# A change to a kernel

A Trainium2 kernel in raw Bass. Each change is traced through the code before it is run; then its result is given, and at the end why.

## The inputs

From the reference program:

~~~python
kernel_name = 'mk_lm_tower_d2_tok_ids512_r4_e5d470'
~~~

The reference program's inputs, by name, type and shape:

~~~text
x: int32 [128, 128]
L0_tok_conv_w: float32 [128, 8000, 3]
L0_attn_Wq: float32 [128, 128]
L0_attn_Wk: float32 [128, 128]
L0_attn_Wv: float32 [128, 128]
L0_attn_gn_weight: float32 [128]
L0_attn_gn_bias: float32 [128]
L0_ffn_gate_w: float32 [128, 8]
L0_ffn_gate_b: float32 [8]
L0_ffn_w1: float32 [8, 128, 512]
L0_ffn_b1: float32 [8, 512]
L0_ffn_w2: float32 [8, 512, 128]
L0_ffn_b2: float32 [8, 128]
L1_attn_wq: complex64 [8, 16, 16]
L1_attn_wk: complex64 [8, 16, 16]
L1_attn_wv: complex64 [8, 16, 16]
L1_attn_w1: complex64 [128, 128]
L1_attn_w2: complex64 [128, 128]
L1_attn_gn_scale: float32 [128]
L1_attn_gn_bias: float32 [128]
L1_ffn_gfc1_w: float32 [128, 128]
L1_ffn_gfc1_b: float32 [128]
L1_ffn_gfc2_w: float32 [8, 128]
L1_ffn_gfc2_b: float32 [8]
L1_ffn_W1: float32 [512, 128]
L1_ffn_b1: float32 [512]
L1_ffn_W2: float32 [128, 512]
L1_ffn_b2: float32 [128]
L1_ffn_ln_g: float32 [128]
L1_ffn_ln_b: float32 [128]
L1_ffn_tv_W1: float32 [8, 512, 128]
L1_ffn_tv_b1: float32 [8, 512]
L1_ffn_tv_W2: float32 [8, 128, 512]
L1_ffn_tv_b2: float32 [8, 128]
L1_ffn_tv_ln_g: float32 [8, 128]
L1_ffn_tv_ln_b: float32 [8, 128]
~~~

## The kernel

This version passes the check below. Parts that the changes do not touch are left out, as marked.

~~~python
from contextlib import ExitStack
import numpy as np
import concourse.bass as bass
from concourse import mybir
ALU = mybir.AluOpType
ACT = mybir.ActivationFunctionType
AX = mybir.AxisListType
F32 = mybir.dt.float32
I32 = mybir.dt.int32
U32 = mybir.dt.uint32
P = 128
T = 128
D = 128
NB = 128
GB = 4
GT = GB * T
NG = NB // GB
# ... lines 18 to 46 left out
def run_groups(eng, step, tail=2):
    for n in range(HEAD):
        step(Group(n, n % 2, n // 2), "first" if n == 0 else "middle")
    with eng.Fori(0, (NG - HEAD - tail) // 2) as j:
        step(Group(j * 2 + HEAD, 0, j + HEAD // 2), "middle")
        step(Group(j * 2 + HEAD + 1, 1, j + HEAD // 2), "middle")
    for n in range(NG - tail, NG):
        step(Group(n, n % 2, n // 2), {NG - 1: "last", NG - 2: "last but one"}.get(n, "near the end"))
def over(ap, shape):
    return ap.to_broadcast(shape)
def retention_phase(nc, h_all, w_all, pos_all, counts, sent_d, ids_d, table_d, wq_d, wqs_d, wkkv_d,
                    gn_w_d, gn_b_d, tabs_d, tabs_c_d, gate_w_d, gate_c_d):
    with ExitStack() as ctx:
        def sb(name, shape, dt=F32):
            return ctx.enter_context(nc.sbuf_tensor("a_" + name, shape, dt))
        def sem(name):
            return ctx.enter_context(nc.semaphore("a_" + name))
        ps = [ctx.enter_context(nc.psum_tensor(f"a_bank{i}", [P, 512], F32)) for i in range(8)]
# ... lines 65 to 109 left out
        taken = sb("taken", [P, GB + 1, E])
        spot = sb("place", [P, GB, E])
        stats = sb("stats", [P, GB, 6])
        xT = sb("xT", [P, 2, GT])
        kx = sb("kx", [P, GB, D])
        ksum = sb("ksum", [P, GB * HEADS])
        kcen = sb("kcen", [P, GB, D])
        ksq = sb("ksq", [P, GB, D])
        kvs = sb("kvs", [P, GB * HEADS])
        kstd = sb("kstd", [P, GB * HEADS])
        krs = sb("krs", [P, GB * HEADS])
        kn = sb("kn", [P, GB, D])
        qa = sb("qa", [P, GT])
        qb = sb("qb", [P, GT])
        qx = sb("qx", [P, GT])
        qsig = sb("qsig", [P, GT])
        qeo = sb("qeo", [P, 2, GB, 2, T])
        kT = sb("kT", [P, 2, GB, T])
        vpad = sb("vpad", [P, 2, GB, HEADS // 2, 4, DH])
        masked = sb("masked", [P, 4, 2, 2, T])
        ids_loaded = sem("ids_loaded")
        loaded = sem("loaded")
        consts = sem("consts")
        ids_ready = sem("ids_ready")
        tok_made = sem("tok_made")
        h_ready = sem("h_ready")
        stats_ready = sem("stats_ready")
        mv_ready = sem("mv_ready")
        std_ready = sem("std_ready")
        rstd_ready = sem("rstd_ready")
        xn_ready = sem("xn_ready")
        x_turned = sem("x_turned")
        xT_ready = sem("xT_ready")
        k_full = sem("k_full")
        krot_ready = sem("krot_ready")
        v_ready = sem("v_ready")
        kx_ready = sem("kx_ready")
        ksum_ready = sem("ksum_ready")
        kcen_ready = sem("kcen_ready")
        ksq_ready = sem("ksq_ready")
        kvs_ready = sem("kvs_ready")
        kstd_ready = sem("kstd_ready")
        krs_ready = sem("krs_ready")
        kn_ready = sem("kn_ready")
        k_turned = sem("k_turned")
        kT_ready = sem("kT_ready")
        q_full = sem("q_full")
        qrot_ready = sem("qrot_ready")
        qx_ready = sem("qx_ready")
        qsig_ready = sem("qsig_ready")
        q_ready = sem("q_ready")
        scored = sem("scored")
        mask_done = sem("mask_done")
        pv_done = sem("pv_done")
        outT_ready = sem("outT_ready")
        out_turned = sem("out_turned")
        fin_done = sem("fin_done")
        mid_stats = sem("mid_stats")
        mid_mv = sem("mid_mv")
        mid_std = sem("mid_std")
        mid_rstd = sem("mid_rstd")
        mid_shift = sem("mid_shift")
        shift_ready = sem("shift_ready")
        mid_xn = sem("mid_xn")
        mid_turned = sem("mid_turned")
        mid_xT = sem("mid_xT")
        gated = sem("gated")
        lg_ready = sem("lg_ready")
        top_ready = sem("top_ready")
        index_ready = sem("index_ready")
        chosen_step = sem("chosen_step")
        counted = sem("counted")
        ranked = sem("ranked")
        place_step = sem("place_step")
        placed = sem("placed")
        kept = sem("kept")
        pos_kept = sem("pos_kept")
        weights_step = sem("weights_step")
        gathered = [sem("gathered0"), sem("gathered1")]
        scattered = [sem("scattered0"), sem("scattered1")]
# ... lines 190 to 196 stand in the diff
            sp.dma_start(tabs_c[:], tabs_c_d).then_inc(loaded, 16)
            sp.dma_start(tabs[:], tabs_d).then_inc(loaded, 16)
            sp.dma_start(wkkv[:], wkkv_d).then_inc(loaded, 16)
            sp.dma_start(wq[:], wq_d).then_inc(loaded, 16)
            sp.dma_start(wqs[:], wqs_d).then_inc(loaded, 16)
            sp.dma_start(gn_w[:], gn_w_d).then_inc(loaded, 16)
            sp.dma_start(gn_b[:], gn_b_d).then_inc(loaded, 16)
            sp.dma_start(gate_w[:], gate_w_d).then_inc(loaded, 16)
            sp.dma_start(gate_c[:], gate_c_d).then_inc(loaded, 16)
        @block.gpsimd
        def _(pool):
            def take_ids(g):
                if g.is_past(2):
                    pool.wait_ge(h_ready, g.n - 1)
                pool.tensor_copy(cur_ids[:, g.par * GB:(g.par + 1) * GB],
                                 ids[:, bass.ds(g.n * GB, GB)]).then_inc(ids_ready, 1)
            def gather(g):
                p = g.par
                for b in range(GB):
                    pool.indirect_dma_start(
                        out=rows[:, p, b, :], out_offset=None, in_=table_d,
                        in_offset=bass.IndirectOffsetOnAxis(ap=cur_ids[:, p * GB + b:p * GB + b + 1], axis=0),
                    ).then_inc(gathered[p], 16)
            def scatter(g):
                pool.wait_ge(placed, g.n + 1)
                pool.tensor_copy(pos_all[:, bass.ds(g.n * GB, GB), :], pos_cur[:, g.par, :, :]).then_inc(pos_kept, 1)
                for b in range(GB):
                    for k in range(2):
                        pool.indirect_dma_start(
                            out=sent_d, out_offset=bass.IndirectOffsetOnAxis(
                                ap=pos_cur[:, g.par, b, k:k + 1], axis=0),
                            in_=xn_mid[:, g.par, b, :], in_offset=None).then_inc(scattered[g.par], 16)
            def k_sum(g):
                pool.wait_ge(krot_ready, g.n * GB + GB)
                if g.is_past(1):
                    pool.wait_ge(kcen_ready, g.n)
                pool.tensor_tensor(kx[:], k_parts[:, :, 0:D], k_parts[:, :, D:2 * D], ALU.add).then_inc(kx_ready, 1)
            def q_sum(g):
                pool.wait_ge(qrot_ready, g.n * 2 + 2)
                if g.is_past(1):
                    pool.wait_ge(q_ready, g.n)
                pool.tensor_tensor(qx[:], qa[:], qb[:], ALU.add).then_inc(qx_ready, 1)
            pool.wait_ge(ids_loaded, 16)
            g0, g1 = Group(0, 0, 0), Group(1, 1, 0)
            take_ids(g0)
            take_ids(g1)
            pool.wait_ge(ids_ready, 2)
            gather(g0)
            gather(g1)
            q_sum(g0)
            k_sum(g0)
            for n in (2, 3):
                g = Group(n, n % 2, n // 2)
                take_ids(g)
                pool.wait_ge(ids_ready, n + 1)
                gather(g)
            def step(g, place):
                if place != "last":
                    q_sum(g.after())
                    k_sum(g.after())
                fetched = g.after().after().after().after() if place in ("first", "middle") else None
                if fetched:
                    take_ids(fetched)
                    pool.wait_ge(ids_ready, fetched.n + 1)
                if g.is_past(3):
                    scatter(g.before().before().before())
                if fetched:
                    gather(fetched)
            run_groups(pool, step, tail=4)
            for n in range(NG - 3, NG):
# ... lines 267 to 272 stand in the diff
                pe.wait_ge(gathered[g.par], g.turn * (16 * GB) + 16 * GB)
                if g.is_past(1):
                    pe.wait_ge(xT_ready, g.n)
                nc.tensor.matmul(x_bank[:], shift_dn, rows[:, g.par, :, 0:D], start=True, stop=False)
                nc.tensor.matmul(x_bank[:], shift_up, rows[:, g.par, :, 2 * D:3 * D],
                                 start=False, stop=True).then_inc(tok_made, 1)
            def turn_x(g):
                pe.wait_ge(xn_ready, g.n + 1)
                for b in range(GB):
                    m = nc.tensor.transpose(x_bank[:, b * T:(b + 1) * T], xn[:, b, :], ident)
                m.then_inc(x_turned, 1)
            def q_proj(g, i):
                if i == 0:
                    pe.wait_ge(xT_ready, g.n + 1)
                    if g.is_past(1):
                        pe.wait_ge(kT_ready, g.n)
                elif g.is_past(1):
                    pe.wait_ge(v_ready, g.n * GB)
                nc.tensor.matmul(k_bank[i][:], (wq, wqs)[i][:], xT[:, g.par, :], start=True,
                                 stop=True).then_inc(q_full, 1)
            def kkv(g, b):
                if b < 2:
                    pe.wait_ge(qrot_ready, g.n * 2 + (b + 1))
                else:
                    pe.wait_ge(v_ready, g.n * GB + (b - 1))
                nc.tensor.matmul(k_bank[b % 2][:, 0:3 * D], xT[:, g.par, b * T:(b + 1) * T], wkkv[:],
                                 start=True, stop=True).then_inc(k_full, 1)
            def turn_k(g):
                pe.wait_ge(kn_ready, g.n + 1)
                pe.wait_ge(v_ready, g.n * GB + 3)
                for b in range(GB):
                    m = nc.tensor.transpose(k_bank[0][:, b * T:(b + 1) * T], kn[:, b, :], ident)
                m.then_inc(k_turned, 1)
            def scores(g, u):
                bp, r = u // 4, u % 4
                if u == 0:
                    pe.wait_ge(q_ready, g.n + 1)
                    pe.wait_ge(kT_ready, g.n + 1)
                if u >= 3 or g.is_past(1):
                    pe.wait_ge(mask_done, g.n * 8 + (bank_user(u) + 1))
                rr = slice(32 * r, 32 * r + 32)
                for i in range(2):
                    b = 2 * bp + i
                    m = nc.tensor.matmul(score_bank[u % 3][:, i * 256:(i + 1) * 256], kT[rr, g.par, b, :],
                                         qeo[rr, g.par, b, :, :], start=True, stop=True)
                m.then_inc(scored, 1)
            def pv(g, u):
                bp, r = u // 4, u % 4
                if u == 0:
                    pe.wait_ge(v_ready, g.n * GB + GB)
                    if g.is_past(1):
                        pe.wait_ge(outT_ready, g.n)
                pe.wait_ge(mask_done, g.n * 8 + (u + 1))
                for i in range(2):
                    b = 2 * bp + i
                    for a in range(2):
                        m = nc.tensor.matmul(
                            out_bank[32 * r:32 * r + 32, b * T:(b + 1) * T],
                            vpad[:, g.par, b, r, 2 * a:2 * a + 2, :], masked[:, u % 4, i, a, :],
                            start=(a == 0), stop=(a == 1))
                m.then_inc(pv_done, 1)
            def turn_mid(g):
                pe.wait_ge(mid_xn, g.n + 1)
                if isinstance(g.n, int) and g.n == NG - 1:
                    pe.wait_ge(placed, NG - 1)
                else:
                    pe.wait_ge(fin_done, g.n + 2)
                for b in range(GB):
                    m = nc.tensor.transpose(route_bank[:, b * T:(b + 1) * T], xn_mid[:, g.par, b, :], ident)
                m.then_inc(mid_turned, 1)
            def gate(g):
                pe.wait_ge(mid_xT, g.n + 1)
                for b in range(GB):
                    m = nc.tensor.matmul(route_bank[:, b * E:(b + 1) * E], xT_mid[:, b * T:(b + 1) * T],
                                         gate_w[:], start=True, stop=True)
                m.then_inc(gated, 1)
            def turn_out(g):
                pe.wait_ge(outT_ready, g.n + 1)
                if g.is_past(2):
                    pe.wait_ge(placed, g.n - 1)
# ... lines 353 to 363 left out
            def step(g, place):
# ... lines 365 to 408 left out
                if place == "last":
# ... lines 410 to 415 left out
                    pe.wait_ge(placed, NG)
# ... lines 417 to 431 left out
        @block.scalar
# ... lines 433 to 546 left out
        @block.vector
        def _(dve):
# ... lines 549 to 671 left out
            def place_tokens(g):
# ... lines 673 to 682 left out
                if g.is_past(2):
                    dve.wait_ge(pos_kept, g.n - 1)
                    dve.wait_ge(scattered[g.par], g.turn * (2 * GB * 16))
                v.tensor_copy(pos_cur[:, g.par, :, :], pos_f[:]).then_inc(placed, 1)
            def step(g, place):
# ... lines 688 to 757 left out
                if place == "last":
# ... lines 759 to 772 left out
                    dve.wait_ge(fin_done, NG)
                    mid_ln_stats(g)
                    dve.wait_ge(mid_stats, NG)
# ... lines 776 to 779 left out
                    dve.wait_ge(ranked, NG + 1)
# ... lines 781 to 797 left out
            q_silu(g0)
            k_center(g0)
            k_var(g0)
            k_scale(g0)
            h_sum(g1)
            dve.wait_ge(h_ready, 2)
            ln_stats(g1)
            dve.wait_ge(stats_ready, 2)
            mean_var(g1)
            ln_scale(g1)
            run_groups(dve, step)
            dve.wait_ge(kept, NG)
            largest = top_all[:, :, 0:1]
            v.tensor_tensor(lg_all[:], lg_all[:], over(largest, [P, NB, E]), ALU.subtract).then_inc(weights_step, 1)
            v.tensor_tensor(top_all[:, :, 1], top_all[:, :, 1], top_all[:, :, 0], ALU.subtract).then_inc(weights_step, 1)
            dve.wait_ge(weights_step, 4)
            v.tensor_reduce(exp_sum[:], lg_all[:], AX.X, ALU.add).then_inc(weights_step, 1)
            dve.wait_ge(weights_step, 5)
            v.reciprocal(exp_sum[:], exp_sum[:]).then_inc(weights_step, 1)
            dve.wait_ge(weights_step, 6)
            v.scalar_tensor_tensor(out=share[:], in0=top_all[:, :, 1], scalar=-1.0, in1=exp_sum[:],
                                   op0=ALU.add, op1=ALU.mult).then_inc(weights_step, 1)
def experts_phase(nc, pos_all, counts, sent_d, done_d, pack_d, slot_d, ident_d):
    with ExitStack() as ctx:
        def sb(name, shape, dt=F32):
            return ctx.enter_context(nc.sbuf_tensor("b_" + name, shape, dt))
        def sem(name):
            return ctx.enter_context(nc.semaphore("b_" + name))
        J = TILE // P
        C = FF // P
        x_bank, *y_bank = (ctx.enter_context(nc.psum_tensor(f"b_bank{i}", [P, 512], F32)) for i in range(3))
        h_bank = [ctx.enter_context(nc.psum_tensor(f"b_hbank{i}", [P, 512], F32)) for i in range(C)]
        ident = sb("ident", [P, P])
        slot_no = sb("slot_no", [P, SLOTS])
        counts_up = sb("counts_up", [P, E], I32)
        tiles_i = sb("tiles_i", [P, E], I32)
        tiles = sb("tiles", [P, E])
        ends = sb("ends", [P, E + 1])
        behind = sb("behind", [P, SLOTS, E])
        before = sb("before", [P, SLOTS, E])
        expert_f = sb("expert_f", [P, SLOTS])
        start_f = sb("start_f", [P, SLOTS])
        within = sb("within", [P, SLOTS])
        row_a = sb("row_a", [P, SLOTS])
        slot_row = sb("slot_row", [P, SLOTS], I32)
        slot_expert = sb("slot_expert", [P, SLOTS], I32)
        list_end_i = sb("list_end_i", [P, E], I32)
        pos_f = sb("pos_f", [P, 2, NB, 2])
        moved = sb("moved", [P, NB, 2])
        fewer = sb("fewer", [P, E])
        zeros = sb("zeros", [P, J, D])
        x = sb("x", [P, 2, J, D])
        w = sb("w", [P, 2, B2])
        b2 = sb("b2", [P, 2, D])
        xT = sb("xT", [P, TILE])
        hT = sb("hT", [P, C, TILE])
        y = sb("y", [P, 2, J, D])
        loaded = sem("loaded")
        zeroed = sem("zeroed")
        ends_ready = sem("ends_ready")
        table_step = sem("table_step")
        place_step = sem("place_step")
        padded = sem("padded")
        x_loaded = [sem("x_loaded0"), sem("x_loaded1")]
        w_loaded = [sem("w_loaded0"), sem("w_loaded1")]
        b2_loaded = [sem("b2_loaded0"), sem("b2_loaded1")]
        x_turned = sem("x_turned")
        xT_ready = sem("xT_ready")
        h_full = sem("h_full")
        h_act = sem("h_act")
        h_dve = sem("h_dve")
        y_full = sem("y_full")
        y_ready = sem("y_ready")
        stored = [sem("stored0"), sem("stored1")]
        TABLE = 20
        def run_slots(eng, step):
            step(Group(0, 0, 0), "first")
            step(Group(1, 1, 0), "middle")
            with eng.Fori(0, (SLOTS - 3) // 2) as j:
                step(Group(j * 2 + 2, 0, j + 1), "middle")
# ... lines 878 to 884 stand in the diff
            sp.dma_start(slot_no[:], slot_d).then_inc(loaded, 16)
            sp.wait_ge(zeroed, 1)
            for i in range(E - 1):
                sp.dma_start(sent_d[E * LIST + i * TILE:E * LIST + (i + 1) * TILE, :]
                             .rearrange("(p j) d -> p j d", j=J), zeros[:]).then_inc(padded, 16)
            sp.wait_ge(table_step, TABLE)
            sp.wait_ge(ends_ready, 1)
            for e in range(E // 2):
                end = sp.value_load(list_end_i[0:1, e:e + 1], min_val=0, max_val=E * LIST - TILE)
                sp.dma_start(sent_d[bass.ds(end, TILE), :].rearrange("(p j) d -> p j d", j=J),
                             zeros[:]).then_inc(padded, 16)
            sp.wait_ge(padded, 16 * (2 * E - 1))
            def load(s, place):
                p = s.par
                sp.wait_ge(table_step, TABLE)
                if s.is_past(2):
                    sp.wait_ge(x_turned, s.n - 1)
                row = sp.value_load(slot_row[0:1, bass.ds(s.n, 1)], min_val=0, max_val=E * LIST + (E - 2) * TILE)
                sp.dma_start(x[:, p, :, :], sent_d[bass.ds(row, TILE), :]
                             .rearrange("(p j) d -> p j d", j=J)).then_inc(x_loaded[p], 16)
                sp.wait_ge(table_step, TABLE)
                if s.is_past(2):
                    sp.wait_ge(y_full, s.n - 1)
                e = sp.value_load(slot_expert[0:1, bass.ds(s.n, 1)], min_val=0, max_val=E - 1)
                sp.dma_start(w[:, p, :], pack_d[bass.ds(e, 1), :, 0:B2]
                             .rearrange("o p f -> p (o f)")).then_inc(w_loaded[p], 16)
                if s.is_past(2):
                    sp.wait_ge(y_ready, s.n - 1)
                sp.dma_start(b2[:, p, :], pack_d[bass.ds(e, 1), :, B2:PACK]
                             .rearrange("o p f -> p (o f)")).then_inc(b2_loaded[p], 16)
            run_slots(sp, load)
        @block.gpsimd
        def _(pool):
            pool.memset(zeros[:], 0.0).then_inc(zeroed, 1)
            steps = 0
            def then(ins):
                nonlocal steps
                steps += 1
                ins.then_inc(place_step, 1)
                pool.wait_ge(place_step, steps)
            pool.wait_ge(table_step, TABLE)
            then(pool.tensor_copy(pos_f[:, 0, :, :], pos_all[:]))
            then(pool.tensor_scalar(fewer[:], tiles[:], float(TILE), float(-LIST), ALU.mult, ALU.add))
            then(pool.tensor_copy(pos_f[:, 1, :, :], pos_f[:, 0, :, :]))
            for e in range(1, E):
                then(pool.tensor_scalar(moved[:], pos_f[:, 0, :, :], float(e * LIST), fewer[:, e - 1:e],
                                        ALU.is_ge, ALU.mult))
                then(pool.tensor_tensor(pos_f[:, 1, :, :], pos_f[:, 1, :, :], moved[:], ALU.add))
            then(pool.tensor_copy(pos_all[:], pos_f[:, 1, :, :]))
            def store(s, place):
                pool.wait_ge(y_ready, s.n + 1)
                pool.dma_start(done_d[bass.ds(s.n * TILE, TILE), :].rearrange("(p j) d -> p j d", j=J),
                               y[:, s.par, :, :]).then_inc(stored[s.par], 16)
            run_slots(pool, store)
            pool.wait_ge(stored[0], 16 * ((SLOTS + 1) // 2))
            pool.wait_ge(stored[1], 16 * (SLOTS // 2))
        @block.tensor
        def _(pe):
            def turn_x(s):
                pe.wait_ge(x_loaded[s.par], s.turn * 16 + 16)
                if s.is_past(1):
                    pe.wait_ge(xT_ready, s.n)
                for j in range(J):
                    m = nc.tensor.transpose(x_bank[:, j * P:(j + 1) * P], x[:, s.par, j, :], ident[:])
                m.then_inc(x_turned, 1)
            def up(s):
                pe.wait_ge(w_loaded[s.par], s.turn * 16 + 16)
                pe.wait_ge(xT_ready, s.n + 1)
                for c in range(C):
                    if s.is_past(1):
                        pe.wait_ge(h_act if c % 2 == 0 else h_dve, s.n * 2 - 1 + c // 2)
                    nc.tensor.matmul(h_bank[c][:], w[:, s.par, c * P:(c + 1) * P], xT[:],
                                     start=True, stop=True).then_inc(h_full, 1)
            def down(s):
                if s.is_past(2):
                    pe.wait_ge(y_ready, s.n - 1)
                for c in range(C):
                    pe.wait_ge(h_act if c % 2 == 0 else h_dve, s.n * 2 + 1 + c // 2)
                    for j in range(J):
                        m = nc.tensor.matmul(y_bank[s.par][:, j * D:(j + 1) * D], hT[:, c, j * P:(j + 1) * P],
# ... lines 965 to 975 left out
        @block.scalar
# ... lines 977 to 1002 left out
        @block.vector
# ... lines 1004 to 1056 left out
def complex_retention_phase(nc, h_all, w_all, pos_all, done_d, wqk_d, wv_d, w1_d, w2_d, gn_d, decay_d, k_decay_d,
                            q_decay_d, blocks_d, ident_d, tv, tv_d, tv_loaded):
    with ExitStack() as ctx:
        def sb(name, shape, dt=F32):
            return ctx.enter_context(nc.sbuf_tensor("c_" + name, shape, dt))
        def sem(name):
            return ctx.enter_context(nc.semaphore("c_" + name))
        ps = [ctx.enter_context(nc.psum_tensor(f"c_bank{i}", [P, 512], F32)) for i in range(8)]
        score_bank, z_bank, post_bank, work = ps[0:4], ps[4], ps[5], ps[6:8]
        wqk = sb("wqk", [P, 4, D])
        bilinear = sb("bilinear", [P, 2, D])
        wv = sb("wv", [P, 2, D])
        wv_sum = sb("wv_sum", [P, 2 * HEADS])
        w1 = sb("w1", [P, D])
        w2 = sb("w2", [P, D])
        w2_bias = sb("w2_bias", [P, D])
        gn = sb("gn", [P, 2])
        decay = sb("decay", [P, 4, L])
        k_decay = sb("k_decay", [P, D])
        q_decay = sb("q_decay", [P, L])
        blocks = sb("blocks", [P, 34])
        ident = sb("ident", [P, P])
        eps = sb("eps", [P, 1])
        pair_mask, of_head = blocks[:, 0:32], (blocks[:, 32:33], blocks[:, 33:34])
        cur_pos = sb("cur_pos", [P, 2, GB, 2], U32)
        rows = sb("rows", [P, 2, GB, 2, D])
        first_in = sb("first_in", [P, GB, D])
        stats = sb("stats", [P, GB, 6])
        mv = sb("mv", [P, GB, 2])
        std = sb("std", [P, GB])
        rstd = sb("rstd", [P, GB])
        shift = sb("shift", [P, GB])
        xn = sb("xn", [P, 2, GB, D])
        xT = sb("xT", [P, 2, GT])
        x_heads = sb("x_heads", [P, 2, GB, 2, 2, L])
        q = sb("q", [P, 2, 2, GB, T])
        q_late = sb("q_late", [P, 2, 2, GB, L])
        k_early = sb("k_early", [P, GB, D])
        vx = sb("vx", [P, 2, GB, 2, D])
        state = sb("state", [P, 2, GB, 32])
        masked = sb("masked", [P, 2, 4, 2, 2, 2, L])
        z = sb("z", [P, 2, GB, T])
        silu = sb("silu", [P, 2, GT])
        ysq = sb("ysq", [P, GB, D])
        yvs = sb("yvs", [P, GB * HEADS])
        ystd = sb("ystd", [P, GB * HEADS])
        yrs = sb("yrs", [P, GB * HEADS])
        yn = sb("yn", [P, GB, D])
        zT = sb("zT", [P, GT])
        loaded = sem("loaded")
        prepared = sem("prepared")
        pos_ready = sem("pos_ready")
        gathered = [sem("gathered0"), sem("gathered1")]
        row_step = sem("row_step")
        h_ready = sem("h_ready")
        mv_ready = sem("mv_ready")
        std_ready = sem("std_ready")
        scale_step = sem("scale_step")
        xn_ready = sem("xn_ready")
        x_turned = sem("x_turned")
        x_copied = sem("x_copied")
        q_full = sem("q_full")
        q_ready = sem("q_ready")
        edge_ready = sem("edge_ready")
        gate_full = sem("gate_full")
        silu_ready = sem("silu_ready")
        v_full = sem("v_full")
        v_ready = sem("v_ready")
        state_full = sem("state_full")
        state_ready = sem("state_ready")
        scored = sem("scored")
        mask_done = sem("mask_done")
        z_full = sem("z_full")
        z_ready = sem("z_ready")
        y_full = sem("y_full")
        ysq_ready = sem("ysq_ready")
        yvs_ready = sem("yvs_ready")
        ystd_ready = sem("ystd_ready")
        yrs_ready = sem("yrs_ready")
        yn_ready = sem("yn_ready")
        yn_turned = sem("yn_turned")
        zT_ready = sem("zT_ready")
# ... lines 1139 to 1145 stand in the diff
                             (decay, decay_d), (k_decay, k_decay_d), (q_decay, q_decay_d), (blocks, blocks_d)):
                sp.dma_start(dst[:], src).then_inc(loaded, 16)
            sp.wait_ge(h_done, 1)
            sp.dma_start(tv[:], tv_d).then_inc(tv_loaded, 16)
        @block.gpsimd
        def _(pool):
            def take_pos(g):
                if g.is_past(2):
                    pool.wait_ge(h_ready, g.n - 1)
                pool.tensor_copy(cur_pos[:, g.par, :, :], pos_all[:, bass.ds(g.n * GB, GB), :]).then_inc(pos_ready, 1)
            def gather(g):
                for b in range(GB):
                    for k in range(2):
                        pool.indirect_dma_start(
                            out=rows[:, g.par, b, k, :], out_offset=None, in_=done_d,
                            in_offset=bass.IndirectOffsetOnAxis(ap=cur_pos[:, g.par, b, k:k + 1], axis=0),
                        ).then_inc(gathered[g.par], 16)
            def scale_k(g):
                pool.wait_ge(xn_ready, g.n + 1)
                if g.is_past(1):
                    pool.wait_ge(state_full, g.n)
                pool.tensor_tensor(k_early[:], xn[:, g.par, :, :], over(k_decay[:].unsqueeze(1), [P, GB, D]),
                                   ALU.mult).then_inc(edge_ready, 1)
            def scale_q(g):
                pool.wait_ge(q_ready, g.n * 2 + 2)
                if g.is_past(2):
                    pool.wait_ge(z_full, g.n * 2 - 2)
                pool.tensor_tensor(
                    q_late[:, g.par, :, :, :].rearrange("p c b t -> p (c b) t"),
                    q[:, g.par, :, :, L:T].rearrange("p c b t -> p (c b) t"),
                    over(q_decay[:].unsqueeze(1), [P, 2 * GB, L]), ALU.mult).then_inc(edge_ready, 1)
            pool.wait_ge(loaded, 16 * LOADS)
            g0, g1, g2 = Group(0, 0, 0), Group(1, 1, 0), Group(2, 0, 1)
            take_pos(g0)
            take_pos(g1)
            pool.wait_ge(pos_ready, 2)
            gather(g0)
            gather(g1)
            take_pos(g2)
            pool.wait_ge(pos_ready, 3)
            gather(g2)
            scale_k(g0)
            scale_q(g0)
            def step(g, place):
                nxt = None if place == "last" else g.after()
                fetched = nxt.after().after() if not isinstance(g.n, int) or g.n < NG - 3 else None
                if fetched:
                    take_pos(fetched)
                    pool.wait_ge(pos_ready, fetched.n + 1)
                if nxt:
                    scale_k(nxt)
                if fetched:
                    gather(fetched)
                if nxt:
                    scale_q(nxt)
            run_groups(pool, step, tail=4)
        @block.tensor
        def _(pe):
            def turn_x(g):
                pe.wait_ge(xn_ready, g.n + 1)
                if g.is_past(1):
                    pe.wait_ge(state_ready, g.n)
                for b in range(GB):
                    m = nc.tensor.transpose(work[0][:, b * T:(b + 1) * T], xn[:, g.par, b, :], ident[:])
                m.then_inc(x_turned, 1)
            def q_proj(g, i):
                if i == 0:
                    pe.wait_ge(x_copied, g.n * 3 + 1)
                    if g.is_past(1):
                        pe.wait_ge(v_ready, g.n * 2)
                else:
                    pe.wait_ge(x_copied, g.n * 3 + 3)
                nc.tensor.matmul(work[1 - i][:], bilinear[:, i, :], xT[:, g.par, :], start=True,
                                 stop=True).then_inc(q_full, 1)
            def gate(g, place):
                if place == "last":
                    pe.wait_ge(v_ready, g.n * 2 + 2)
                else:
                    pe.wait_ge(q_ready, g.n * 2 + 3)
                nc.tensor.matmul(work[1][:], w1[:], xT[:, g.par, :], start=True, stop=True).then_inc(gate_full, 1)
# ... lines 1226 to 1359 left out
        @block.scalar
# ... lines 1361 to 1452 left out
        @block.vector
# ... lines 1454 to 1606 left out
def merged_phase(nc, h_all, out_d, tv, tv_loaded, rows9_d, coef_d, gfc1_d, gfc1_b_d, gfc2_d, gfc2_b_d, diag_d, ident_d):
    with ExitStack() as ctx:
        def sb(name, shape, dt=F32):
            return ctx.enter_context(nc.sbuf_tensor("d_" + name, shape, dt))
        def sem(name):
            return ctx.enter_context(nc.semaphore("d_" + name))
        ps = [ctx.enter_context(nc.psum_tensor(f"d_bank{i}", [P, 512], F32)) for i in range(8)]
        h_bank, out_bank, turn_bank, gate_bank = (ps[0:2], ps[2:4]), ps[4:6], ps[6], ps[7]
        rows9 = sb("rows9", [E + 1, FF + 3 * D])
        b1_rows, b2_rows, ln_rows = rows9[:, 0:FF], rows9[:, FF:FF + D], rows9[:, FF + D:]
        coef = sb("coef", [E + 1, P])
        ones = sb("ones", [E + 1, P])
        ln_gb = sb("ln_gb", [P, 2, D])
        gfc1 = sb("gfc1", [P, D])
        gfc1_b = sb("gfc1_b", [P, 1])
        gfc2 = sb("gfc2", [P, ROWS])
        gfc2_b = sb("gfc2_b", [ROWS, 1])
        diag = sb("diag", [ROWS, SPLIT])
        ident = sb("ident", [P, P])
        eps = sb("eps", [P, 1])
        x_stats = sb("x_stats", [P, GB, 6])
        x_mv = sb("x_mv", [P, 2, SEQS, 2])
        x_std = sb("x_std", [P, GB])
        x_rstd = sb("x_rstd", [P, 2, SEQS])
        xn = sb("xn", [P, GB, D])
        xT = sb("xT", [P, 2, SEQS, T])
        gh = sb("gh", [P, GB, T])
        gh_sum = sb("gh_sum", [P, SEQS])
        g = sb("g", [ROWS, 2, SEQS])
        g_diag = sb("g_diag", [ROWS, SPLIT, SEQS])
        b1m = sb("b1m", [P, 2, FF // P, SEQS])
        b2g = sb("b2g", [E + 1, 2, GB, D])
        wm = sb("wm", [P, SEQS, 2, FF])
        hT = sb("hT", [P, 2, FF // P, T])
        res = sb("res", [P, 2, GB, D])
        r_stats = sb("r_stats", [P, GB, 6])
        r_mv = sb("r_mv", [P, GB, 2])
        r_std = sb("r_std", [P, GB])
        r_rstd = sb("r_rstd", [P, GB])
        loaded = sem("loaded")
        consts = sem("consts")
        ln_made = sem("ln_made")
        ln_kept = sem("ln_kept")
        x_stats_ready = sem("x_stats_ready")
        x_mv_ready = sem("x_mv_ready")
        x_std_ready = sem("x_std_ready")
        x_rstd_ready = sem("x_rstd_ready")
        xn_ready = sem("xn_ready")
        x_again = sem("x_again")
        x_turned = sem("x_turned")
        xT_ready = sem("xT_ready")
        gate_full = sem("gate_full")
        gh_ready = sem("gh_ready")
        g_made = sem("g_made")
        g_ready = sem("g_ready")
        b1_made = sem("b1_made")
        b1m_ready = sem("b1m_ready")
        g_diag_ready = sem("g_diag_ready")
        b2g_ready = sem("b2g_ready")
        full = (sem("full_act"), sem("full_dve"))
        emptied = (sem("emptied_act"), sem("emptied_dve"))
        out_full = sem("out_full")
        res_ready = sem("res_ready")
        r_stats_ready = sem("r_stats_ready")
        r_mv_ready = sem("r_mv_ready")
        r_std_ready = sem("r_std_ready")
        r_rstd_ready = sem("r_rstd_ready")
        norm_ready = sem("norm_ready")
        scaled = sem("scaled")
        shifted = sem("shifted")
        h_done = sem("h_done")
        stored = sem("stored")
        LOADS = 8
        PG = SEQS // GB
        C = FF // P
        FILLS = BLOCKS // 2 + 1
        USES = FILLS + SEQS
        def bank_of(q, who, n):
            return h_bank[who][(q.par * USES + n) % 2]
        def block_cols(k):
            return min(SPLIT, FF - k * SPLIT)
        def pair(n):
            return [k for k in (2 * n, 2 * n + 1) if k < BLOCKS]
        def run_passes(eng, step):
            step(Group(0, 0, 0), "first")
            with eng.Fori(0, (PASSES - 2) // 2) as j:
# ... lines 1693 to 1699 stand in the diff
                             (gfc2_b, gfc2_b_d), (diag, diag_d), (rows9, rows9_d), (coef, coef_d)):
                sp.dma_start(dst[:], src).then_inc(loaded, 16)
            def store(q, place):
                for i in range(PG):
                    sp.wait_ge(h_done, q.n * PG + (i + 1))
                    at = bass.ds(q.n * SEQS + i * GB, GB)
                    sp.dma_start(out_d.rearrange("b t d -> t b d")[:, at, :], h_all[:, at, :]).then_inc(stored, 16)
            run_passes(sp, store)
            sp.wait_ge(stored, 16 * NG)
        @block.gpsimd
        def _(pool):
            def spread_g(q):
                pool.wait_ge(g_ready, q.n + 1)
                pool.tensor_tensor(g_diag[:], over(g[:, q.par, :].unsqueeze(1), [ROWS, SPLIT, SEQS]),
                                   over(diag[:].unsqueeze(2), [ROWS, SPLIT, SEQS]), ALU.mult).then_inc(g_diag_ready, 1)
            def b2_by_g(q, i):
                pool.wait_ge(g_ready, q.n + 1)
                if i >= 2 or q.is_past(1):
                    pool.wait_ge(out_full, q.n * PG + (i - 1))
                pool.tensor_tensor(b2g[:, i % 2, :, :], over(b2_rows.unsqueeze(1), [E + 1, GB, D]),
                                   over(g[0:E + 1, q.par, i * GB:(i + 1) * GB].unsqueeze(2), [E + 1, GB, D]),
                                   ALU.mult).then_inc(b2g_ready, 1)
            def close(q, i):
                n = q.n * PG + (i + 1)
                r = res[:, i % 2, :, :]
                pool.wait_ge(norm_ready, n)
                pool.tensor_tensor(r, r, over(ln_gb[:, 0, :].unsqueeze(1), [P, GB, D]), ALU.mult).then_inc(scaled, 1)
                pool.wait_ge(scaled, n)
                pool.tensor_tensor(r, r, over(ln_gb[:, 1, :].unsqueeze(1), [P, GB, D]), ALU.add).then_inc(shifted, 1)
                pool.wait_ge(shifted, n)
                at = bass.ds(q.n * SEQS + i * GB, GB)
                pool.tensor_tensor(h_all[:, at, :], h_all[:, at, :], r, ALU.add).then_inc(h_done, 1)
            def step(q, place):
                nxt = None if place == "last" else q.after()
                b2_by_g(q, 2)
                close(q, 0)
                b2_by_g(q, 3)
                close(q, 1)
                if nxt:
                    spread_g(nxt)
                close(q, 2)
                if nxt:
                    b2_by_g(nxt, 0)
                    b2_by_g(nxt, 1)
                close(q, 3)
            pool.memset(eps[:], EPS).then_inc(consts, 1)
            pool.memset(ones[:], 1.0).then_inc(consts, 1)
            pool.wait_ge(loaded, 16 * LOADS)
            pool.wait_ge(ln_kept, 1)
            spread_g(Group(0, 0, 0))
            b2_by_g(Group(0, 0, 0), 0)
            b2_by_g(Group(0, 0, 0), 1)
            run_passes(pool, step)
        @block.tensor
        def _(pe):
            def turn_x(q, i):
                pe.wait_ge(xn_ready, q.n * PG + (i + 1))
                if i or q.is_past(1):
                    pe.wait_ge(xT_ready, q.n * PG + i)
                for b in range(GB):
                    m = nc.tensor.transpose(turn_bank[:, b * T:(b + 1) * T], xn[:, b, :], ident[:])
                m.then_inc(x_turned, 1)
            def gate_hidden(q, i):
                pe.wait_ge(xT_ready, q.n * PG + (i + 1))
                if i:
                    pe.wait_ge(gh_ready, q.n * PG + i)
                elif q.is_past(1):
                    pe.wait_ge(b1m_ready, q.n)
                nc.tensor.matmul(gate_bank[:], gfc1[:], xT[:, q.par, i * GB:(i + 1) * GB, :], start=True,
                                 stop=True).then_inc(gate_full, 1)
            def make_g(q):
                pe.wait_ge(gh_ready, q.n * PG + PG)
                nc.tensor.matmul(gate_bank[0:ROWS, 0:SEQS], gfc2[:], gh_sum[:], start=True, stop=True).then_inc(g_made, 1)
            def make_b1(q):
                pe.wait_ge(g_ready, q.n + 1)
                for c in range(C):
                    m = nc.tensor.matmul(gate_bank[:, c * SEQS:(c + 1) * SEQS], b1_rows[:, c * P:(c + 1) * P],
                                         g[0:E + 1, q.par, :], start=True, stop=True)
                m.then_inc(b1_made, 1)
            def merge(q):
# ... lines 1780 to 1847 left out
        @block.scalar
# ... lines 1849 to 1924 left out
        @block.vector
        def _(dve):
# ... lines 1927 to 1992 left out
            def step(q, place):
# ... lines 1994 to 2020 left out
                if place == "last":
                    residual(q, PG - 1)
                    dve.wait_ge(r_stats_ready, NG)
# ... lines 2024 to 2067 left out
def build(nc, a, out):
# ... lines 2069 to 2071 left out
    with ExitStack() as ctx:
        tv_loaded = ctx.enter_context(nc.semaphore("tv_loaded"))
        tv = ctx.enter_context(nc.sbuf_tensor("tv", [ROWS, 2, BLOCKS, P], F32))
        h_all = ctx.enter_context(nc.sbuf_tensor("h_all", [P, NB, D], F32))
        with ExitStack() as routed:
            w_all = routed.enter_context(nc.sbuf_tensor("w_all", [P, NB, 2], F32))
            pos_all = routed.enter_context(nc.sbuf_tensor("pos_all", [P, NB, 2], U32))
            counts = routed.enter_context(nc.sbuf_tensor("counts", [P, E], F32))
# ... lines 2080 to 2130 left out
~~~

## The check

Each version is built for the chip and then run in the instruction-level simulator with its race detector on. The run must end, and the outputs must be finite and agree with the reference within bounds. A version can fail by a data race, a semaphore race, a deadlock, NaN or inf, wrong values, a read of memory that it has not written, or a refusal by the build. The simulator fills memory that was never written with NaN and refuses most reads of bytes that still belong to an earlier tile.

## Change 1, to the kernel above

~~~diff
--- before.py
+++ after.py
@@ -190,7 +190,7 @@
         LOADS = 9
         def bank_user(u):
             return u - 3 if u >= 2 else u - 2
-        block = ctx.enter_context(nc.Block())
+        block = ctx.enter_context(nc.Block(no_gpsimd_drain=True))
         @block.sync
         def _(sp):
             sp.dma_start(ids[:], ids_d).then_inc(ids_loaded, 16)
@@ -267,6 +267,7 @@
                 scatter(Group(n, n % 2, n // 2))
             for i in range(2):
                 pool.wait_ge(scattered[i], (NG // 2) * (2 * GB) * 16)
+            pool.wait_ge(pos_kept, NG)
         @block.tensor
         def _(pe):
             def tok(g):
@@ -878,7 +879,7 @@
                 step(Group(j * 2 + 3, 1, j + 1), "middle")
             step(Group(SLOTS - 1, 0, (SLOTS - 1) // 2), "last")
         assert SLOTS % 2 == 1
-        block = ctx.enter_context(nc.Block())
+        block = ctx.enter_context(nc.Block(no_gpsimd_drain=True))
         @block.sync
         def _(sp):
             sp.dma_start(ident[:], ident_d).then_inc(loaded, 16)
@@ -1139,7 +1140,7 @@
         projected = sem("projected")
         h_done = sem("h_done")
         LOADS = 10
-        block = ctx.enter_context(nc.Block())
+        block = ctx.enter_context(nc.Block(no_gpsimd_drain=True))
         @block.sync
         def _(sp):
             for dst, src in ((ident, ident_d), (wqk, wqk_d), (wv, wv_d), (w1, w1_d), (w2, w2_d), (gn, gn_d),
@@ -1693,7 +1694,7 @@
                 step(Group(j * 2 + 1, 1, j), "middle")
                 step(Group(j * 2 + 2, 0, j + 1), "middle")
             step(Group(PASSES - 1, 1, PASSES // 2 - 1), "last")
-        block = ctx.enter_context(nc.Block())
+        block = ctx.enter_context(nc.Block(no_gpsimd_drain=True))
         @block.sync
         def _(sp):
             for dst, src in ((ident, ident_d), (gfc1, gfc1_d), (gfc1_b, gfc1_b_d), (gfc2, gfc2_d),
~~~

### Trace

1. The hunks in order.
   - Hunk 1: the first phase's `nc.Block()` gains `no_gpsimd_drain=True`.
   - Hunk 2: `pool.wait_ge(pos_kept, NG)` becomes the last instruction of that phase's Pool stream; it touches `pos_kept`, which counts the copies into `pos_all`.
   - Hunks 3, 4, 5: the same argument on the expert, complex retention and merged phases' blocks.
   - No buffer, bank, shape or index changes.

2. What the argument takes away. By its name, the block's end no longer drains the Pool engine. The Trainium skill, "GPSIMD Engine Reference", states that an instruction completes when all eight cores are done, and that this gates only what waits on its semaphore. So every Pool instruction whose memory a later phase reads or reuses needs a wait or an explicit drain that covers its completion, on Pool or elsewhere, before that use. Otherwise its write can run into the next phase's reuse of the SBUF.

3. First phase, `pos_kept`. `NG = NB // GB` = 128/4 = 32. In `step`, `if g.is_past(3)` scatters group n-3, so n = 3..31 gives groups 0..28. The loop after `run_groups` adds 29, 30, 31. That makes 32 increments, so `wait_ge(pos_kept, 32)` is reachable and is met only by all of them. No deadlock.

4. Is that wait needed? The vector engine waits `pos_kept, g.n - 1`, which for n = 31 is 30. The wait before `pos_cur` is rewritten therefore leaves the last two copies into `pos_all` uncovered. The next phase reads `pos_all` on Pool itself, through `then(pool.tensor_copy(pos_f[:, 0, :, :], pos_all[:]))`. The hunk 2 line closes both copies.

5. First phase, scatters. Each group issues 4·2 DMAs of 16, that is 128 per group. Each parity has 16 groups, so 2048. The kept line asks `(NG // 2) * (2 * GB) * 16` = 16·8·16 = 2048. All the scatters' stores to `sent_d` and their reads of `xn_mid` and `pos_cur` have landed.

6. First phase, the other Pool work.
   - `take_ids`: groups 0 and 1 are covered by `ids_ready, 2`, groups 2 and 3 by `n + 1`, each later one by `fetched.n + 1`. With `tail=4` the middle steps end at n = 27 and fetch group 31, so the last wait is 32.
   - Gathers: PE waits `gathered[g.par], g.turn * (16 * GB) + 16 * GB`; for group 31 (turn 15) that is 1024, all of its parity.
   - `q_sum` and `k_sum` of group 31 run in the step of n = 30. Their results go through `qx_ready` and `kx_ready`. The waiting lines of the consumers are left out. PE's `kn_ready` and `q_ready` waits lie downstream of those sums, so the work cannot proceed without consumers of `qx` and `kx`.

7. Expert phase. Can anything on Pool outlive it? `memset(zeros)` raises `zeroed`, which `sp.wait_ge(zeroed, 1)` meets. Every table instruction goes through `then`, whose `pool.wait_ge(place_step, steps)` follows each one, including the final copy into `pos_all`. SLOTS is odd, so parity 0 has (SLOTS+1)/2 stores and parity 1 has SLOTS//2; the two `stored` waits are exactly those totals. Nothing is outstanding on Pool, and `done_d` is complete before phase three gathers it.

8. Complex retention phase. `take_pos` for groups 0..2 is met by `pos_ready` 2 and 3. Fetching runs for n < 29, so up to group 31, with `fetched.n + 1` = 32. Thus the last read of `pos_all`, whose space is freed afterwards, has completed. Gathers raise `gathered`, and `scale_k` and `scale_q` raise `edge_ready`; their final consumers stand in omitted lines. The printed `state_full` and `z_full` guards show that PE uses `k_early` and `q_late`, while the waits themselves are unseen. No missing wait is shown.

9. Merged phase. Each `close` waits `scaled` and `shifted` at n on Pool, then raises `h_done`. SP waits `h_done` up to `q.n * PG + (i + 1)` for the last store, and then `stored, 16 * NG`. The last addition to `h_all` is therefore complete and stored. `spread_g` and `b2_by_g` of the last pass feed PE before `out_full`, which leads to `norm_ready`, a condition of the last `close`. The two `consts` memsets come early; their waits are left out, but the buffers serve the norms and the matmul with `b2g`.

10. Could the removed drain have covered an unwaited DMA on Pool's queue? Pool's DMAs in the printed code are gathers, scatters and `store`. Scatters and `store` are awaited on Pool, and first-phase gathers on PE. Third-phase gathers fill `rows`, which `first_in` and `h_ready` depend on. SP-issued loads never relied on a Pool drain.

11. Weighing. The riskiest access is the tail of copies into `pos_all` in the first phase, where two copies had no other completion wait; `pool.wait_ge(pos_kept, NG)` closes it with an exact count. Remaining exposure lies in left-out consumer waits on `edge_ready`, `consts` and the third-phase `gathered`. The forecast is a pass, with a data race or semaphore race as the only real alternatives.

Verdict before the run: it passes the check (chance of passing: 90 in 100).

### Result

The version passed the check. It also gave the right result on a Trainium2 chip.

## Why change 1 passed

A near version failed with a data race:

~~~text
RaceCondition: Single-core race (core 0)
READ(pos_all) without proper synchronization with prior op WRITE(pos_all) which is Pool instruction #500, but this READ is only synchronized with Pool instructions through #491.
Prior Instruction I-550 :  PL TensorCopy wait:S[a_placed]>=31 out=[dt.uint32@pos_all_set+240:[[256, 128], [1, 8]]] in=[dt.uint32@a_pos_cur_set:[[16, 128], [1, 8]]]  update:S[a_pos_kept]++1
Current Instruction I-3778 :  PL TensorCopy wait:S[b_table_step]>=20 out=[dt.float32@b_pos_f_set:[[512, 128], [1, 256]]] in=[dt.uint32@pos_all_set:[[256, 128], [1, 256]]]  update:S[b_place_step]++1
~~~

From that version to this one:

~~~diff
--- before.py
+++ after.py
@@ -268,4 +268,5 @@
             for i in range(2):
                 pool.wait_ge(scattered[i], (NG // 2) * (2 * GB) * 16)
+            pool.wait_ge(pos_kept, NG)
         @block.tensor
         def _(pe):
~~~

The easiest place to break is the end of the first phase. `scatter` raises `pos_kept` once for each copy into `pos_all`. The only other printed wait on it is `dve.wait_ge(pos_kept, g.n - 1)`, which at n = 31 asks for 30, so groups 30 and 31 have no completion wait there. The `scattered` waits do not cover them: they count the scatters, not the copies into `pos_all`.

The added `pool.wait_ge(pos_kept, NG)` asks for all 32 increments, and 32 calls of `scatter` give them.

The near version lacks that line, and its message names the pair. I-550 is Pool #500 and waits `a_placed>=31`, hence group 30, writing at offset 240 = 30·8. I-3778 is the copy of all `pos_all` into `pos_f`. The gap from #491 to #500 is nine, one copy plus eight scatters, so #491 is likely group 29's copy, where the vector wait of 30 stops.

The deciding rule is the checker's, in the message: a Pool read needs synchronization with an earlier Pool write. In the kernel before the change, the plain `nc.Block()` likely drained Pool at the block's end. Both copies start at partition 0, so each core reads only partitions it wrote; the GPSIMD page reports stale reads only across cores. The near version on a chip: not run.

The trace in hindsight. Step 4 decided it: 31 - 1 = 30 leaves two of 32 copies uncovered, and the added wait closes both. The message confirms the first of them, group 30. The counts of 32, 2048 and 1024 recompute. Step 2 took the argument's meaning from its name. Steps 6, 8 and 9 rested on consumer waits in left-out lines, for `qx_ready`, `kx_ready`, `edge_ready` and `consts`, and step 10 assumed how `rows` is awaited in the third phase. The pass settles those doubts for the checker, and the chip run gave the right result.

To carry over. When the Pool drain at a block's end is switched off, count for each Pool write the last completion wait that covers it; a reuse guard that trails by two groups leaves the final two writes open to the next phase's read.
